# A change to a kernel

A Trainium2 kernel in raw Bass. Each change is traced through the code before it is run; then its result is given, and at the end why.

## The inputs

From the reference program:

~~~python
kernel_name = 'mk_metaformer_d1_conv_nchw256_r2_ce81ca'
~~~

The reference program's inputs, by name, type and shape:

~~~text
x: float32 [4, 128, 32, 32]
L0_conv_offset_w: float32 [27, 128, 3, 3]
L0_conv_offset_b: float32 [27]
L0_conv_dcn_w: float32 [128, 128, 3, 3]
L0_ffn_W_gat: float32 [128, 16]
L0_ffn_att_src: float32 [4, 4]
L0_ffn_att_dst: float32 [4, 4]
L0_ffn_b_gat: float32 [16]
L0_ffn_ln_gamma: float32 [16]
L0_ffn_ln_beta: float32 [16]
L0_ffn_W1: float32 [4, 128, 256]
L0_ffn_b1: float32 [4, 256]
L0_ffn_W2: float32 [4, 256, 128]
L0_ffn_b2: float32 [4, 128]
L0_ffn_edge_index: int32 [2, 524288]
~~~

## The kernel

This version passes the check below. Parts that the changes do not touch are left out, as marked.

~~~python
from contextlib import ExitStack
import concourse.bass as bass
from concourse import mybir
P = 128
ALU = mybir.AluOpType
ACT = mybir.ActivationFunctionType
AX = mybir.AxisListType
F32 = mybir.dt.float32
BF16 = mybir.dt.bfloat16
I32 = mybir.dt.int32
RMAX = bass.bass_isa.ReduceOp.max
class Steps:
    def __init__(self, sem):
        self.sem, self.base, self.n = sem, 0, 0
    def now(self):
        return self.base + self.n
    def add(self, ins):
        ins.then_inc(self.sem, 1)
        self.n += 1
def metaformer(nc, x, offw, offb, dcnw, wgat, att_s, att_d, b_gat, ln_g, ln_b, w1, b1, w2, b2, edges, out,
               general_always=False):
    B, C, H, W = x.shape
    HW = H * W
    M = B * HW
    NT = M // P
    TB = HW // P
    K = 9
    NOFF = 3 * K
    HEADS, NE = att_s.shape
    HE = HEADS * NE
    HID = w1.shape[2]
    NF = HID // P
    EC = edges.shape[1] // P
    SHIFTS = [0, 1, W, W + 1]
    FRONT = W + 1
    EPS_C, EPS_T = 1e-6, 1e-5
    SEG = 256
    NSEG = EC // SEG
    CAP = 64
    PCAP = 16
    PICKED = 104
    OWN = 56
    REST = 96
    SUB = 10
    NSUB = NT // 4
    PC = SUB * NSUB
    ROW = HEADS + HEADS * (NE + 1)
    VAL = HEADS * (NE + 1)
    LO = 64
    assert PC == OWN + REST // 4 and CAP // 8 + 1 == K and EC % SEG == 0 and NSEG * 2 == NT and M == LO * LO and NE == 4
    with ExitStack() as ctx:
        def sb(name, shape, dt=F32):
            return ctx.enter_context(nc.sbuf_tensor(name, shape, dt))
        def sem(name):
            return ctx.enter_context(nc.semaphore(name))
        cells = nc.dram_tensor("cells", [FRONT + M, 4 * C], F32)
        src_rows = nc.dram_tensor("src_rows", [M, ROW], F32)
        dst_rows = nc.dram_tensor("dst_rows", [M, HEADS], F32)
# ... lines 59 to 62 left out
        PH, PW = H + 2, W + 2
        padded = sb("padded", [P, B * PH * PW])
        ringed = padded[:, :].rearrange("p (b y x) -> p b y x", b=B, y=PH)
        onehots = padded[:, 0:4096].bitcast(BF16).rearrange("p (h a j c) -> p h a j c", h=2, a=2, j=LO)
        late_at = [0]
        def late(shape):
            n = 1
            for d in shape[1:]:
                n *= d
            late_at[0] += n
            assert late_at[0] <= B * PH * PW
            flat = padded[:, late_at[0] - n:late_at[0]]
            if len(shape) == 3:
                return flat.rearrange("p (a b) -> p a b", b=shape[2])
            return flat.rearrange("p (a b c) -> p a b c", b=shape[2], c=shape[3])
        arena = sb("arena", [P, 2 * EC + 2 * K * 4 * C])
        edge_i = arena[:, 0:2 * EC].bitcast(I32).rearrange("p (s e) -> p s e", s=2)
        edge_f = edge_i
        cell = arena[:, 2 * EC:].rearrange("p (u k c f) -> p u k c f", u=2, k=K, c=4)
        y_exp = arena[:, 0:NT * NE * C].rearrange("p (i e c) -> p i e c", i=NT, e=NE)
        NSC, NST = 6912, 2 * K * C
        scratch = sb("scratch", [P, NSC])
        samp = scratch[:, NSC - NST:].rearrange("p (u k c) -> p u k c", u=2, k=K)
        ident = sb("ident", [P, P])
        last_row = sb("last_row", [P, P])
        fold = sb("fold", [P, 2, P])
        offw_sb = sb("offw_sb", [P, K, 32])
        dcnw_sb = sb("dcnw_sb", [P, K, C])
        PROJ = HE + 2 * HEADS
        wgat_sb = sb("wgat_sb", [P, PROJ])
        w1_sb = sb("w1_sb", [P, NE, HID])
        w2_sb = sb("w2_sb", [P, NE, NF, C])
        b1_sb = sb("b1_sb", [P, NE, NF])
        b2_sb = sb("b2_sb", [P, NE, C])
        offb_sb = sb("offb_sb", [P, NOFF])
        small = sb("small", [P, 5, HE])
        iota_i = arena[:, 2 * EC:2 * EC + P].bitcast(I32)
        att_products = arena[:, 2 * EC + P:2 * EC + P + HE]
        iota_f = sb("iota_f", [P, P])
        lanes = sb("lanes", [P, LO, CAP // 2], BF16)
        part_i = sb("part_i", [P, 4], I32)
        part_f = sb("part_f", [P, 4])
        zero_bf = sb("zero_bf", [P, 2 * LO], BF16)
        zero_f = sb("zero_f", [P, 320])
        pool_gate = sb("pool_gate", [P, 2])
        dve_gate = sb("dve_gate", [P, 64])
        stats = sb("stats", [P, NT, 6])
        st_a = sb("st_a", [P, 3, NT])
        mean = sb("mean", [P, NT])
        rstd = sb("rstd", [P, NT])
        shift = sb("shift", [P, NT])
        idx_i = sb("idx_i", [P, NT, K], I32)
        corner_w = sb("corner_w", [P, NT, 4, K])
        keys = sb("keys", [P, SEG])
        kept = sb("kept", [P, CAP + 8])
        kept_i = sb("kept_i", [P, 3, CAP], I32)
        kept_lohi = sb("kept_lohi", [P, 2, CAP], BF16)
        pairs1 = sb("pairs1", [P, NSEG * PCAP])
        pairs2 = sb("pairs2", [P, PICKED + 8])
        lost = sb("lost", [P, 2])
        pk_i = sb("pk_i", [P, 4, PC], I32)
        pk_src = sb("pk_src", [P, PC], I32)
        pk_row = sb("pk_row", [P, PC])
        pk_lo = sb("pk_lo", [P, PC])
        pk_hi = sb("pk_hi", [P, PC])
        pk_void = sb("pk_void", [P, PC])
        hist_sb = sb("hist_sb", [P, LO])
        count = sb("count", [P, NT])
        trow = late([P, NT, ROW])
# ... lines 132 to 147 left out
        NR = 4
# ... lines 149 to 153 left out
        sums = late([P, NT, VAL])
        dn = late([P, 6, NT, HEADS])
        score = late([P, NT, NE])
        gate = late([P, NT, NE])
        cmp = scratch[:, 6656:6912].rearrange("p (n i) -> p n i", n=8)
        general_i = sb("general_i", [P, 1], I32)
        GC = 8
        g_edge = sb("g_edge", [P, 2, GC], I32)
        g_int = sb("g_int", [P, 2, GC], I32)
        g_lohi = sb("g_lohi", [P, 2, GC])
        beta_mean = sb("beta_mean", [P, NE])
        act_gate = sb("act_gate", [P, 4])
        off_sb = scratch[:, 0:NT * NOFF].rearrange("p (t c) -> p t c", c=NOFF)
        TK = NT * K
        OROWS = 8
        NCH = H // OROWS
        col_sums = scratch[:, NSC - 2 * OROWS * W - NOFF:NSC - NOFF].rearrange("p (u f) -> p u f", u=2)
        add_taps = scratch[:, NSC - NOFF:NSC]
        (py, px, cy, cx, hy0, hy1, hx0, hx1, mask) = (
            scratch[:, NT * NOFF + n * TK:NT * NOFF + (n + 1) * TK].rearrange("p (t k) -> p t k", k=K) for n in range(9))
        (cy_i, cx_i, by_i, bx_i, bt_i) = (
            scratch[:, NT * NOFF + (9 + n) * TK:NT * NOFF + (10 + n) * TK].bitcast(I32).rearrange("p (t k) -> p t k", k=K)
            for n in range(5))
        bigf = arena[:, NT * NE * C:NT * NE * C + NT * VAL]
        big = bigf[:, :].rearrange("p (i h f) -> p i h f", h=HEADS, f=NE + 1)
        at = NT * NE * C + NT * VAL
        rest = arena[0:32, at:at + 4 * (PICKED - OWN)]
        rest_top = arena[0:32, at + 4 * (PICKED - OWN):at + 4 * (PICKED - OWN) + REST + 8]
        N_ENDS = sum((FRONT > shift) + (shift > 0) for shift in SHIFTS)
        POOL_CONST = 9
        HID_CREDIT = 2
        QUARTER = [range(SUB * e // NE, SUB * (e + 1) // NE) for e in range(NE)]
        banks = [ctx.enter_context(nc.psum_tensor(f"bank{n}", [P, 512], F32)) for n in range(8)]
        x_in = [sem(f"x_in{b}") for b in range(B)]
        w_in, offw_in = sem("w_in"), sem("offw_in")
        ident_ready, ring_ready, pad_ready, add_ready = (sem(n) for n in ("ident_ready", "ring_ready", "pad_ready",
                                                                          "add_ready"))
        cols_done, cols_copied = sem("cols_done"), sem("cols_copied")
        e_in = sem("e_in")
        pool_step = sem("pool_step")
        x_turned, x_copied = sem("x_turned"), sem("x_copied")
        var_ready, root_done = sem("var_ready"), sem("root_done")
        zeros_ready, ends_out = sem("zeros_ready"), sem("ends_out")
        general_known = sem("general_known")
        g_rows_in = [[sem(f"general_{n}_in{u}") for n in ("src", "dst")] for u in range(2)]
        (g_step, g_free, g_edges_in, g_idx, g_lg, g_ex, g_spread, g_used, g_sums, g_gate) = (
            sem("general_" + n) for n in ("step", "free", "edges_in", "idx", "lg", "ex", "spread", "used", "sums",
                                          "gate"))
        normed, n_turned, n_copied = sem("normed"), sem("n_turned"), sem("n_copied")
        cells_out = [sem(f"cells_out{b}") for b in range(B)]
        off_done, off_read, mask_done = sem("off_done"), sem("off_read"), sem("mask_done")
        dve = sem("dve")
        sampled = sem("sampled")
        cells_in = [sem(f"cells_in{s}") for s in range(6)]
        scaled_a, scaled_v, turned, samp_ready, conv_done, conv_read = (
            sem(n) for n in ("scaled_a", "scaled_v", "turned", "samp_ready", "conv_done", "conv_read"))
        hot_ready, hist_done = sem("hot_ready"), sem("hist_done")
        hist_copied = sem("hist_copied")
        t_normed, t_turned, t_copied = sem("t_normed"), sem("t_turned"), sem("t_copied")
        table_in = sem("table_in")
        shift_ready, t_normed_a, w_att_ready = sem("shift_ready"), sem("t_normed_a"), sem("w_att_ready")
        proj_done, rows_ready, rows_out = sem("proj_done"), sem("rows_ready"), sem("rows_out")
        amax_ready, amax_done, last_done = sem("amax_ready"), sem("amax_done"), sem("last_done")
# ... lines 217 to 229 left out
        PARAMS = [(offb_sb[:, :], offb.partition_broadcast(P)), (dcnw_sb[:, :, :], dcnw), (wgat_sb[:, 0:HE], wgat),
# ... lines 231 to 237 left out
        def _(sp):
# ... lines 239 to 274 left out
                with sp.Fori(0, EC // GC) as it:
                    sp.wait_ge(g_free, it + 1)
                    for s in range(2):
                        sp.dma_start(g_edge[:, s, :], edges[s].rearrange("(p e) -> p e", p=P)[:, bass.ds(it * GC, GC)])\
                            .then_inc(g_edges_in, 16)
            for g in range(NT // 4):
                sp.wait_ge(res_copied, g + 1)
                b, h = divmod(g, TB // 4)
                sp.dma_start(out[b].rearrange("c h w -> c (h w)")[:, h * 512:(h + 1) * 512],
                             chan[:, g * 512:(g + 1) * 512]).then_inc(res_out, 16)
            sp.wait_ge(res_out, 16 * (NT // 4))
        @block.gpsimd
        def _(pool):
            st = Steps(pool_step)
            st.add(nc.gpsimd.memset(ident[:, :], 0.0))
            pool.wait_ge(pool_step, st.now())
            nc.gpsimd.affine_select(out=ident[:, :], in_=ident[:, :], compare_op=ALU.not_equal, fill=1.0,
                                    base=0, pattern=[[-1, P]], channel_multiplier=1).then_inc(ident_ready, 1)
            nc.gpsimd.memset(ringed[:, :, ::PH - 1, :], 0.0)
            nc.gpsimd.memset(ringed[:, :, 1:PH - 1, ::PW - 1], 0.0).then_inc(ring_ready, 1)
            st.add(nc.gpsimd.memset(last_row[:, :], 1.0))
            pool.wait_ge(pool_step, st.now())
            st.add(nc.gpsimd.affine_select(out=last_row[:, :], in_=last_row[:, :], compare_op=ALU.is_ge, fill=0.0,
                                           base=-(P - 1), pattern=[[0, P]], channel_multiplier=1))
            st.add(nc.gpsimd.iota(iota_i[:, :], [[1, P]], base=0, channel_multiplier=0))
            st.add(nc.gpsimd.iota(part_i[:, 0:1], [[0, 1]], base=0, channel_multiplier=1))
            st.add(nc.gpsimd.iota(by_i, [[0, B], [P // W, TB], [1, 3], [0, 3]], base=-1, channel_multiplier=0))
            st.add(nc.gpsimd.iota(bx_i, [[0, NT], [0, 3], [1, 3]], base=-1, channel_multiplier=0))
            st.add(nc.gpsimd.iota(bt_i, [[HW, B], [0, TB], [0, K]], base=FRONT, channel_multiplier=0))
            st.add(nc.gpsimd.iota(lanes[:, :, :], [[1, LO], [0, CAP // 2]], base=0, channel_multiplier=0,
                                  allow_small_or_imprecise_dtypes=True))
            assert st.n == POOL_CONST, st.n
            for b in range(B):
                pool.wait_ge(cells_out[b], 64)
            pool.wait_ge(ends_out, 16 * N_ENDS)
            for t in range(NT):
                u = t % 2
                if t % TB == 0:
                    pool.wait_ge(sampled, t // TB + 1)
                for g in range(3):
                    if t >= 2:
                        pool.wait_ge(turned, 3 * (t - 2) + g + 1)
                    for k in range(3 * g, 3 * g + 3):
                        nc.gpsimd.indirect_dma_start(
                            cell[:, u, k, :, :].rearrange("p c f -> p (c f)"), None, cells[:, :],
                            bass.IndirectOffsetOnAxis(ap=idx_i[:, t, k:k + 1], axis=0))\
                            .then_inc(cells_in[3 * u + g], 16)
            pool.wait_ge(amax_ready, 1)
            nc.gpsimd.partition_all_reduce(amax[:, :], amax_p[:, :], P, RMAX).then_inc(amax_done, 1)
            pool.wait_ge(rows_out, 64)
            for p in range(NSUB):
                u = p % 2
                if p == 0:
                    pool.wait_ge(pair_idx_ready, 1)
                if p * SUB < OWN <= (p + 1) * SUB - 1:
                    pool.wait_ge(pair_idx_ready, 2)
                if p >= 2:
                    pool.wait_ge(pair_used, p - 1)
                for c in range(SUB):
                    j = p * SUB + c
                    nc.gpsimd.indirect_dma_start(
                        src_got[:, u, c, :], None, src_rows[:, :],
                        bass.IndirectOffsetOnAxis(ap=pk_src[:, j:j + 1], axis=0)).then_inc(pair_in[u], 16)
                    nc.gpsimd.indirect_dma_start(
                        dst_got[:, u, c, :], None, dst_rows[:, :],
                        bass.IndirectOffsetOnAxis(ap=pk_i[:, 2, j:j + 1], axis=0)).then_inc(pair_in[u], 16)
            pool.wait_ge(lost_ready, 1)
            nc.gpsimd.partition_all_reduce(lost_all[:, :], lost[:, 0:1], P, RMAX).then_inc(lost_done, 1)
            pool.wait_ge(general_known, 1)
            general = pool.value_load(general_i[0:1, 0:1], min_val=0, max_val=1)
            with pool.If(general == 1):
                nc.gpsimd.memset(pool_gate[:, 0:2], 0.0).then_inc(g_gate, 1)
                with pool.Fori(0, EC // GC // 2) as it:
                    for u in range(2):
                        pool.wait_ge(g_idx, 2 * it + u + 1)
                        pool.wait_ge(g_gate, 2 * it + u + 1)
                        nc.gpsimd.tensor_tensor(pool_gate[:, 0:1], ident[:, 0:1], ident[:, 1:2], ALU.add).then_inc(g_gate, 1)
                        for c in range(GC):
                            nc.gpsimd.indirect_dma_start(
                                src_got[:, 0, c, :], None, src_rows[:, :],
                                bass.IndirectOffsetOnAxis(ap=src_idx[:, 0, c:c + 1], axis=0)).then_inc(g_rows_in[u][0], 16)
                            nc.gpsimd.indirect_dma_start(
                                dst_got[:, 0, c, :], None, dst_rows[:, :],
                                bass.IndirectOffsetOnAxis(ap=dst_idx[:, 0, c:c + 1], axis=0)).then_inc(g_rows_in[u][1], 16)
            pool.wait_ge(gates_ready, 1)
            for g in range(NT // 4):
                if g == NT // 4 - 1:
                    pool.wait_ge(y_ready, NE * NSUB + 2)
                for t in range(4 * g, 4 * g + 2):
                    ins = nc.gpsimd.tensor_scalar(y_exp[:, t, 1, :], y_exp[:, t, 1, :], gate[:, t, 1:2], None, ALU.mult)
                ins.then_inc(second_weighed, 1)
        @block.tensor
        def _(pe):
# ... lines 368 to 378 left out
            def add_columns(m):
                pe.wait_ge(cols_copied, m + 1)
                b, j = divmod(m, NCH)
                for q in range(2):
                    o = (2 * j + q) * 32
                    mm = nc.tensor.matmul(banks[4 + b][:, o:o + NOFF], col_sums[0:96, m % 2, q * P:(q + 1) * P],
                                          add_taps[0:96, :], start=True, stop=True)
                mm.then_inc(off_done, 1)
            pe.wait_ge(offw_in, 16)
# ... lines 388 to 413 left out
            pe.wait_ge(off_read, B)
            hist = banks[7][:, 0:2 * LO]
            nc.tensor.matmul(hist, zero_bf[:, :], zero_bf[:, :], start=True, stop=False).then_inc(hist_done, 1)
            def turn(m):
                t, g = divmod(m, 3)
                pe.wait_ge(scaled_a, m + 1)
                pe.wait_ge(scaled_v, m + 1)
                for j in range(3):
                    for c in range(4):
                        mm = nc.tensor.matmul(banks[g][:, j * P:(j + 1) * P], cell[:, t % 2, 3 * g + j, c, :], ident[:, :],
                                              is_transpose=True, start=(c == 0), stop=(c == 3))
                mm.then_inc(turned, 1)
            def weigh(m):
                t, g = divmod(m, 3)
                pe.wait_ge(samp_ready, m + 1)
                if g == 0 and t >= 2:
                    pe.wait_ge(conv_read, t - 1)
                for k in range(3 * g, 3 * g + 3):
                    mm = nc.tensor.matmul(banks[3 + t % 2][:, 0:C], samp[:, t % 2, k, :], dcnw_sb[:, k, :],
                                          start=(k == 0), stop=(k == K - 1))
                if g == 2:
                    mm.then_inc(conv_done, 1)
            for m in range(3 * NT):
# ... lines 437 to 439 left out
                if m % 6 == 5:
                    pe.wait_ge(hot_ready, m // 6 + 1)
                    for c in range(CAP // 2):
                        both = [onehots[:, h, :, :, c].rearrange("p a j -> p (a j)") for h in range(2)]
                        mm = nc.tensor.matmul(hist, both[0], both[1], start=False, stop=False)
                    mm.then_inc(hist_done, 1)
            weigh(3 * NT - 1)
            nc.tensor.matmul(hist, zero_bf[:, :], zero_bf[:, :], start=False, stop=True).then_inc(hist_done, 1)
            pe.wait_ge(w_att_ready, 1)
            for g in range(NT // 4 + 1):
# ... lines 450 to 456 left out
                if g >= 1:
                    pe.wait_ge(t_copied, g)
                    for t in range(4 * g - 4, 4 * g):
                        i = t % (NT // 2)
                        mm = nc.tensor.matmul(banks[2 + t // (NT // 2)][:, i * PROJ:(i + 1) * PROJ],
                                              chan[:, t * P:(t + 1) * P], wgat_sb[:, :], start=True, stop=True)
                    if g % (NT // 8) == 0:
                        mm.then_inc(proj_done, 1)
# ... lines 465 to 468 left out
            pe.wait_ge(rows_ready, 2)
            nc.tensor.matmul(banks[6][:, 0:ROW], last_row[:, :], trow[:, NT - 1, :], start=True, stop=True)\
                .then_inc(last_done, 1)
            half = NT // 2 * VAL
            sum_bank = [banks[0][:, 0:half], banks[1][:, 0:half]]
            for h in range(2):
                pe.wait_ge(t_copied, NT // 4)
                mm = nc.tensor.matmul(sum_bank[h], zero_f[:, 0:P], zero_f[:, 0:half], start=True, stop=False)
            mm.then_inc(spread_used, NR)
            def up(s, e):
                chunk = chan[:, s * 512:(s + 1) * 512]
                for f in range(NF):
                    n = e * NF + f
                    pe.wait_ge(hid_ready, NE * NF * s + n + 1)
                    nc.tensor.matmul(banks[4 + n % 2][:, :], w1_sb[:, e, f * P:(f + 1) * P], chunk,
                                     start=True, stop=True).then_inc(up_done, 1)
            def down(s, e):
                pe.wait_ge(hid_ready, NE * NF * s + (e + 1) * NF + HID_CREDIT)
                pe.wait_ge(y_ready, NE * s + e + 1)
                for q in range(4):
                    for f in range(NF):
                        mm = nc.tensor.matmul(banks[6 + e % 2][:, q * C:(q + 1) * C],
                                              hid[:, (e % 2) * NF + f, q * P:(q + 1) * P], w2_sb[:, e, f, :],
                                              start=(f == 0), stop=(f == NF - 1))
                mm.then_inc(down_done, 1)
            def add_pairs(s, u, e, last=False):
                for col in QUARTER[e]:
                    pe.wait_ge(spread_ready, SUB * s + col + 1)
                    for h in range(2):
                        mm = nc.tensor.matmul(sum_bank[h], lo_hot[:, u, col, :],
                                              spread[:, (u * SUB + col) % NR, h * NT // 2:(h + 1) * NT // 2, :],
                                              start=False, stop=(last and col == SUB - 1))
                    mm.then_inc(sums_done if last and col == SUB - 1 else spread_used, 1)
# ... lines 502 to 506 left out
            def pair_step(p, u):
                for e in range(NE):
                    up(p + 2, e)
                    add_pairs(p, u, e)
                    down(p + 2, e)
# ... lines 512 to 518 left out
            with pe.If(general == 1):
                for h in range(2):
                    mm = nc.tensor.matmul(sum_bank[h], zero_f[:, 0:P], zero_f[:, 0:half], start=True, stop=False)
                mm.then_inc(g_used, NR)
                with pe.Fori(0, EC // GC) as it:
# ... lines 524 to 530 left out
                for h in range(2):
                    mm = nc.tensor.matmul(sum_bank[h], zero_f[:, 0:P], zero_f[:, 0:half], start=False, stop=True)
                mm.then_inc(g_sums, 1)
            for e in range(NE + 1):
# ... lines 535 to 538 left out
            for g in range(NT // 4):
# ... lines 540 to 546 left out
                for q in range(4):
                    t = 4 * g + q
                    parts = [x_tok[:, t, :], y_exp[:, t, 0, :], y_exp[:, t, 1, :]]
                    for n, part in enumerate(parts):
                        mm = nc.tensor.matmul(banks[4 + g % 2][:, q * P:(q + 1) * P], part, ident[:, :],
                                              is_transpose=True, start=(n == 0), stop=(n == len(parts) - 1))
                mm.then_inc(res_turned, 1)
        @block.scalar
        def _(ac):
            def root(v, n):
                ac.wait_ge(var_ready, n)
                nc.scalar.sqrt(v, v).then_inc(root_done, 1)
            def x_tokens(b):
                for g in range(2 * b, 2 * b + 2):
                    ac.wait_ge(x_turned, g + 1)
                    nc.scalar.copy(x_tok[:, 4 * g:4 * g + 4, :], banks[6 + g % 2][:, :]).then_inc(x_copied, 1)
            def std(b):
                root(rstd[:, b * TB:(b + 1) * TB], b + 1)
            def ring_fill(b):
                for h in range(2):
                    g = 2 * b + h
                    ac.wait_ge(n_turned, g + 1)
                    nc.scalar.copy(ringed[:, b, 1 + 16 * h:17 + 16 * h, 1:W + 1],
                                   banks[2 + g % 2][:, :].rearrange("p (y x) -> p y x", x=W)).then_inc(n_copied, 1)
            def columns(b, chunks):
                for j in chunks:
                    m = b * NCH + j
                    ac.wait_ge(cols_done, m + 1)
                    if m >= 2:
                        ac.wait_ge(off_done, m - 1)
                    for kj in range(3):
                        rows = slice(32 * kj, 32 * kj + 32)
                        ins = nc.scalar.copy(col_sums[rows, m % 2, :].rearrange("p (y x) -> p y x", x=W),
                                             banks[m % 2][rows, 0:OROWS * PW].rearrange("p (y x) -> p y x", x=PW)
                                             [:, :, kj:kj + W])
                    ins.then_inc(cols_copied, 1)
            def sigmoid(b):
                ac.wait_ge(off_read, b + 1)
                nc.scalar.activation(mask[:, b * TB:(b + 1) * TB, :], off_sb[:, b * TB:(b + 1) * TB, 2 * K:3 * K],
                                     ACT.Sigmoid).then_inc(mask_done, 1)
# ... lines 587 to 606 left out
            def scale(m):
                t, g = divmod(m, 3)
                u = t % 2
                if m % (3 * TB) == 0:
                    ac.wait_ge(sampled, t // TB + 1)
                ac.wait_ge(cells_in[3 * u + g], 48 * (t // 2 + 1))
                for k in range(3 * g, 3 * g + 3):
                    for c in range(4 if k == K - 1 else 3):
                        ins = nc.scalar.activation(cell[:, u, k, c, :], cell[:, u, k, c, :], ACT.Copy,
                                                   scale=corner_w[:, t, c, k:k + 1])
                ins.then_inc(scaled_a, 1)
            def evict(m):
                t, g = divmod(m, 3)
                ac.wait_ge(turned, m + 1)
                nc.scalar.copy(samp[:, t % 2, 3 * g:3 * g + 3, :], banks[g][:, 0:3 * P]).then_inc(samp_ready, 1)
# ... lines 622 to 627 left out
            def token_std(b):
                root(rstd[:, b * TB:(b + 1) * TB], B + b + 1)
            def token_norm(b):
                ac.wait_ge(shift_ready, b + 1)
                for t in range(b * TB + 4, b * TB + 8):
                    ins = nc.scalar.activation(n_tok[:, t, :], x_tok[:, t, :], ACT.Identity,
                                               scale=rstd[:, t:t + 1], bias=shift[:, t:t + 1])
                ins.then_inc(t_normed_a, 1)
            def token_channels(g):
                ac.wait_ge(t_turned, g + 1)
                nc.scalar.copy(chan[:, g * 512:(g + 1) * 512], banks[g % 2][:, :]).then_inc(t_copied, 1)
# ... lines 639 to 652 left out
            def hidden(s, e):
                for f in range(NF):
                    n = e * NF + f
                    ac.wait_ge(up_done, NE * NF * s + n + 1)
                    nc.scalar.activation(hid[:, (e % 2) * NF + f, :], banks[4 + n % 2][:, :], ACT.Gelu,
                                         bias=b1_sb[:, e, f:f + 1]).then_inc(hid_ready, 1)
            def pair_exp(s):
                ac.wait_ge(pair_lg, s + 1)
                nc.scalar.activation(ex[:, :, :], lg[:, 3, :, :], ACT.Exp).then_inc(pair_ex, 1)
# ... lines 662 to 665 left out
            def pair_step(p, exp_after):
                for e in range(NE):
                    hidden(p + 2, e)
                    if e == exp_after:
                        pair_exp(p + 1)
# ... lines 671 to 688 left out
            def weigh_outputs(g):
                if g == NT // 4 - 1:
                    ac.wait_ge(y_ready, NE * NSUB + 2)
                for t in range(4 * g, 4 * g + 4):
                    for e in ((0,) if t % 4 < 2 else (0, 1)):
                        ins = nc.scalar.activation(y_exp[:, t, e, :], y_exp[:, t, e, :], ACT.Copy, scale=gate[:, t, e:e + 1])
                ins.then_inc(outputs_weighed, 1)
            def evict_results(g):
                ac.wait_ge(res_turned, g + 1)
                nc.scalar.copy(chan[:, g * 512:(g + 1) * 512], banks[4 + g % 2][:, :]).then_inc(res_copied, 1)
# ... lines 699 to 705 left out
        def _(ve):
            st = Steps(dve)
            V = nc.vector
            def done(ins):
                st.add(ins)
                ve.wait_ge(dve, st.now())
            roots = [0]
            def variance(i0, n, eps):
                s = stats[:, i0:i0 + n, :]
                a, d, v = (st_a[:, j, i0:i0 + n] for j in range(3))
                V.tensor_tensor(a, s[:, :, 1], s[:, :, 4], ALU.add)
                V.tensor_tensor(d, s[:, :, 1], s[:, :, 4], ALU.subtract)
                done(V.tensor_tensor(v, s[:, :, 2], s[:, :, 5], ALU.add))
                V.tensor_scalar(mean[:, i0:i0 + n], a, 0.5, None, ALU.mult)
                done(V.tensor_tensor(d, d, d, ALU.mult))
                done(V.scalar_tensor_tensor(out=v, in0=d, scalar=C / 4.0, in1=v, op0=ALU.mult, op1=ALU.add))
                V.tensor_scalar(rstd[:, i0:i0 + n], v, 1.0 / C, eps, ALU.mult, ALU.add).then_inc(var_ready, 1)
                roots[0] += 1
            def inverse(i0, n):
                ve.wait_ge(root_done, roots[0])
                done(V.reciprocal(rstd[:, i0:i0 + n], rstd[:, i0:i0 + n]))
            V.memset(offw_sb[:, :, NOFF:], 0.0).then_inc(pad_ready, 1)
            V.memset(zero_bf[:, :], 0.0)
            V.memset(zero_f[:, :], 0.0).then_inc(zeros_ready, 1)
            V.memset(lost[:, :], 0.0)
            V.memset(x_all[:, 0, :], 0.0)
            V.memset(fold[:, :, :], 0.0)
            done(V.memset(dve_gate[:, :], 0.0))
            ve.wait_ge(ident_ready, 1)
            for h in range(2):
                V.tensor_tensor(fold[:, h, h * LO:(h + 1) * LO], ident[:, 0:LO], ident[:, LO:P], ALU.add)
            done(V.tensor_tensor(add_taps, ident[:, 0:NOFF], ident[:, 32:32 + NOFF], ALU.add))
            V.tensor_tensor(add_taps, add_taps, ident[:, 64:64 + NOFF], ALU.add).then_inc(add_ready, 1)
            for b in range(B):
                for h in range(2):
                    ve.wait_ge(x_copied, 2 * b + h + 1)
                    for q in range(4):
                        t = b * TB + 4 * h + q
                        ins = V.bn_stats(stats[:, t, :], x_tok[:, t, :])
                done(ins)
                variance(b * TB, TB, EPS_C)
                inverse(b * TB, TB)
                for t in range(b * TB, (b + 1) * TB):
                    ins = V.tensor_scalar(n_tok[:, t, :], x_tok[:, t, :], mean[:, t:t + 1], rstd[:, t:t + 1],
                                          ALU.subtract, ALU.mult)
                ins.then_inc(normed, 1)
            ve.wait_ge(pool_step, POOL_CONST)
            V.tensor_copy(iota_f[:, :], iota_i[:, :])
            V.tensor_scalar(part_i[:, 1:2], part_i[:, 0:1], 5, None, ALU.arith_shift_right)
            done(V.tensor_scalar(part_i[:, 2:3], part_i[:, 0:1], W - 1, None, ALU.bitwise_and))
            done(V.tensor_copy(part_f[:, 1:3], part_i[:, 1:3]))
            def sampling(b):
                i = slice(b * TB, (b + 1) * TB)
                ve.wait_ge(off_done, NCH * (b + 1))
                o = banks[4 + b][:, 0:TB * 32].rearrange("p (t c) -> p t c", c=32)[:, :, 0:NOFF]
                st.add(V.tensor_tensor(off_sb[:, i, :], o, offb_sb[:, :].unsqueeze(1).to_broadcast([P, TB, NOFF]), ALU.add))
                V.tensor_scalar(py[:, i, :], by_i[:, i, :], part_f[:, 1:2], None, ALU.add)
                done(V.tensor_scalar(px[:, i, :], bx_i[:, i, :], part_f[:, 2:3], None, ALU.add))
                dyx = off_sb[:, i, 0:2 * K].rearrange("p t (k s) -> p t k s", s=2)
                V.tensor_tensor(py[:, i, :], py[:, i, :], dyx[:, :, :, 0], ALU.add).then_inc(off_read, 1)
                done(V.tensor_tensor(px[:, i, :], px[:, i, :], dyx[:, :, :, 1], ALU.add))
                for q, c in ((py, cy), (px, cx)):
                    ins = V.tensor_scalar(c[:, i, :], q[:, i, :], -0.5, 0.0, ALU.add, ALU.max)
                done(ins)
                V.tensor_scalar(cy_i[:, i, :], cy[:, i, :], float(H - 2), None, ALU.min)
                done(V.tensor_scalar(cx_i[:, i, :], cx[:, i, :], float(W - 2), None, ALU.min))
                V.tensor_copy(cy[:, i, :], cy_i[:, i, :])
                done(V.tensor_copy(cx[:, i, :], cx_i[:, i, :]))
                V.tensor_tensor(py[:, i, :], py[:, i, :], cy[:, i, :], ALU.subtract)
                V.tensor_tensor(px[:, i, :], px[:, i, :], cx[:, i, :], ALU.subtract)
                done(V.scalar_tensor_tensor(out=cy[:, i, :], in0=cy[:, i, :], scalar=float(W), in1=cx[:, i, :],
                                            op0=ALU.mult, op1=ALU.add))
                V.tensor_tensor(idx_i[:, i, :], cy[:, i, :], bt_i[:, i, :], ALU.add)
                for r, h0, h1 in ((py, hy0, hy1), (px, hx0, hx1)):
                    V.tensor_scalar(h0[:, i, :], r[:, i, :], -1.0, 1.0, ALU.mult, ALU.add)
                    ins = V.tensor_scalar(h1[:, i, :], r[:, i, :], -1.0, 2.0, ALU.mult, ALU.add)
                done(ins)
                for r, h0, h1 in ((py, hy0, hy1), (px, hx0, hx1)):
                    V.scalar_tensor_tensor(out=h0[:, i, :], in0=r[:, i, :], scalar=1.0, in1=h0[:, i, :],
                                           op0=ALU.add, op1=ALU.min)
                    ins = V.scalar_tensor_tensor(out=h1[:, i, :], in0=r[:, i, :], scalar=1.0, in1=h1[:, i, :],
                                                 op0=ALU.mult, op1=ALU.min)
                done(ins)
                ve.wait_ge(mask_done, b + 1)
                for h in (hx0, hx1):
                    V.tensor_scalar(h[:, i, :], h[:, i, :], 0.0, None, ALU.max)
                for h in (hy0, hy1):
                    ins = V.scalar_tensor_tensor(out=h[:, i, :], in0=h[:, i, :], scalar=0.0, in1=mask[:, i, :],
                                                 op0=ALU.max, op1=ALU.mult)
                done(ins)
                for c, (hy, hx) in enumerate(((hy0, hx0), (hy0, hx1), (hy1, hx0), (hy1, hx1))):
                    ins = V.tensor_tensor(corner_w[:, i, c, :], hy[:, i, :], hx[:, i, :], ALU.mult)
                done(ins)
                V.tensor_copy(act_gate[:, 2:3], ident[:, 0:1]).then_inc(sampled, 1)
            ve.wait_ge(w_in, 16 * len(PARAMS))
            done(V.tensor_scalar(small[:, 3:5, :], small[:, 3:5, :], 1.0 / HEADS, None, ALU.mult))
            done(V.tensor_reduce(beta_mean[:, :], small[:, 4, :].rearrange("p (h e) -> p e h", e=NE), AX.X, ALU.add))
            for n in range(2):
                done(V.tensor_tensor(att_products, wgat_sb[:, 0:HE], small[:, n, :], ALU.mult))
                done(V.tensor_reduce(wgat_sb[:, HE + n * HEADS:HE + (n + 1) * HEADS],
                                     att_products.rearrange("p (h e) -> p h e", e=NE), AX.X, ALU.add))
            V.tensor_copy(act_gate[:, 3:4], ident[:, 0:1]).then_inc(w_att_ready, 1)
            for b in range(B):
                sampling(b)
            ve.wait_ge(e_in, 32)
            def corner_tap(t, k):
                if k % 3 == 0:
                    ve.wait_ge(cells_in[3 * (t % 2) + k // 3], 48 * (t // 2 + 1))
                if k == K - 1:
                    return
                spot = cell[:, t % 2, k, 3, :]
                ins = V.tensor_scalar(spot, spot, corner_w[:, t, 3, k:k + 1], None, ALU.mult)
                if k % 3 == 2 or k == K - 2:
                    ins.then_inc(scaled_v, 1)
            def residual(t):
                ve.wait_ge(conv_done, t + 1)
                return V.tensor_tensor(x_tok[:, t, :], banks[3 + t % 2][:, 0:C], x_tok[:, t, :], ALU.add)
            for it in range(NT // 2):
                e_src = edge_f[:, 0, it * SEG:(it + 1) * SEG]
                e_dst = edge_f[:, 1, it * SEG:(it + 1) * SEG]
                ka = keys[:, :]
                done(V.tensor_scalar(ka, e_src, float(M - 1), -float(M), ALU.min, ALU.mult))
                done(V.scalar_tensor_tensor(out=ka, in0=ka, scalar=float(M * (M - 1) + 1), in1=e_dst, op0=ALU.add, op1=ALU.add))
                done(V.scalar_tensor_tensor(out=ka, in0=e_dst, scalar=float(M), in1=ka, op0=ALU.is_lt, op1=ALU.mult))
                for rnd in range(CAP // 8 + 1):
                    top = kept[:, 8 * rnd:8 * rnd + 8]
                    st.add(V.max(top, ka))
                    corner_tap(2 * it, rnd)
                    ve.wait_ge(dve, st.now())
                    if rnd < CAP // 8:
                        done(V.match_replace(ka, top, ka, 0.0))
                st.add(V.tensor_scalar(kept_i[:, 0, :], kept[:, 0:CAP], -1.0, None, ALU.add))
                V.tensor_tensor(lost[:, 0:1], lost[:, 0:1], kept[:, CAP:CAP + 1], ALU.max)
                V.scalar_tensor_tensor(out=lost[:, 1:2], in0=kept[:, PCAP:PCAP + 1], scalar=float(M) + 0.5,
                                       in1=lost[:, 1:2], op0=ALU.is_gt, op1=ALU.max)
                V.tensor_copy(pairs1[:, it * PCAP:(it + 1) * PCAP], kept[:, 0:PCAP])
                ve.wait_ge(dve, st.now())
                V.tensor_scalar(kept_i[:, 1, :], kept_i[:, 0, :], LO - 1, None, ALU.bitwise_and)
                st.add(V.tensor_scalar(kept_i[:, 2, :], kept_i[:, 0, :], 6, None, ALU.arith_shift_right))
                if it > 0:
                    residual(2 * it - 1).then_inc(conv_read, 1)
                ve.wait_ge(dve, st.now())
                st.add(V.tensor_copy(kept_lohi[:, :, :], kept_i[:, 1:3, :]))
                for k in range(3):
                    corner_tap(2 * it + 1, k)
                ve.wait_ge(dve, st.now())
                ve.wait_ge(hist_done, it + 1)
                for h in range(2):
                    digits = kept_lohi[:, h, :].rearrange("p (a c) -> p a c", a=2)
                    ins = V.tensor_tensor(onehots[:, h, :, :, :],
                                          lanes[:, :, :].unsqueeze(1).to_broadcast([P, 2, LO, CAP // 2]),
                                          digits.unsqueeze(2).to_broadcast([P, 2, LO, CAP // 2]), ALU.is_equal)
                    if h == 1:
                        ins.then_inc(hot_ready, 1)
                    for k in range(3 * h + 3, 3 * h + 6):
                        corner_tap(2 * it + 1, k)
                residual(2 * it).then_inc(conv_read, 1)
            done(residual(NT - 1))
            ve.wait_ge(hist_done, NT // 2 + 2)
            V.tensor_copy(hist_sb[0:LO, :], banks[7][0:LO, 0:LO])
            V.tensor_copy(hist_sb[LO:P, :], banks[7][LO:P, LO:2 * LO]).then_inc(hist_copied, 1)
            def token_variance(b):
                for t in range(b * TB, (b + 1) * TB):
                    ins = V.bn_stats(stats[:, t, :], x_tok[:, t, :])
                done(ins)
                variance(b * TB, TB, EPS_T)
            ve.wait_ge(cells_out[B - 1], 64)
            token_variance(0)
            for b in range(B):
                i = slice(b * TB, (b + 1) * TB)
                inverse(b * TB, TB)
                V.scalar_tensor_tensor(out=shift[:, i], in0=mean[:, i], scalar=-1.0, in1=rstd[:, i],
                                       op0=ALU.mult, op1=ALU.mult).then_inc(shift_ready, 1)
                for t in range(b * TB, b * TB + 4):
                    ins = V.tensor_scalar(n_tok[:, t, :], x_tok[:, t, :], mean[:, t:t + 1], rstd[:, t:t + 1],
                                          ALU.subtract, ALU.mult)
                ins.then_inc(t_normed, 1)
                if b < B - 1:
                    token_variance(b + 1)
                if b == 0:
                    V.memset(trow[:, :, :], 1.0)
            def token_rows(h):
                i = slice(h * NT // 2, (h + 1) * NT // 2)
                ve.wait_ge(proj_done, h + 1)
                pv = banks[2 + h][:, 0:NT // 2 * PROJ].rearrange("p (i f) -> p i f", f=PROJ)
                h_of = trow[:, i, HEADS:ROW].rearrange("p i (h f) -> p i h f", h=HEADS)[:, :, :, 1:]
                V.tensor_copy(h_of, pv[:, :, 0:HE].rearrange("p i (h e) -> p i h e", e=NE))
                V.tensor_copy(trow[:, i, 0:HEADS], pv[:, :, HE:HE + HEADS])
                st.add(V.tensor_copy(a_dst[:, i, :], pv[:, :, HE + HEADS:PROJ]))
                ve.wait_ge(dve, st.now())
                V.tensor_copy(act_gate[:, 1:2], ident[:, 0:1]).then_inc(rows_ready, 1)
            token_rows(0)
            def pick_pairs(tops, left, r0, n, last):
                for r in range(r0 // 8, (r0 + n) // 8):
                    top = tops[:, 8 * r:8 * r + 8]
                    done(V.max(top, left))
                    done(V.match_replace(left, top, left, 0.0))
                if last:
                    done(V.max(tops[:, r0 + n:r0 + n + 8], left))
# ... lines 905 to 931 left out
            V.tensor_tensor(dn[:, 0, :, :], a_src, a_dst[:, :, :], ALU.add)
            V.tensor_tensor(dn[:, 1, :, :], a_dst[:, :, :], last_tok[:, 0:HEADS].unsqueeze(1).to_broadcast([P, NT, HEADS]), ALU.add)
            done(V.tensor_tensor(dn[:, 2, :, :], a_dst[:, :, :], amax[:, 0:HEADS].unsqueeze(1).to_broadcast([P, NT, HEADS]), ALU.add))
            done(V.scalar_tensor_tensor(out=dn[:, 0:3, :, :], in0=dn[:, 0:3, :, :], scalar=0.2, in1=dn[:, 0:3, :, :],
                                        op0=ALU.mult, op1=ALU.max))
            V.tensor_tensor(dn[:, 0, :, :], dn[:, 0, :, :], dn[:, 2, :, :], ALU.subtract)
            V.tensor_tensor(dn[:, 1, :, :], dn[:, 1, :, :], dn[:, 2, :, :], ALU.subtract).then_inc(dn_ready, 1)
            def one_hots(u, lo, hi, n):
                V.tensor_tensor(lo_hot[:, u, 0:n, :], iota_f[:, :].unsqueeze(1).to_broadcast([P, n, P]),
                                lo.unsqueeze(2).to_broadcast([P, n, P]), ALU.is_equal)
                V.tensor_tensor(hi_hot[:, u, 0:n, :], iota_f[:, 0:NT].unsqueeze(1).to_broadcast([P, n, NT]),
                                hi.unsqueeze(2).to_broadcast([P, n, NT]), ALU.is_equal)
            def exponents(step, sg, dg, n):
                V.tensor_tensor(lg[:, 0, 0:n, :], sg[:, :, 0:HEADS], dg, ALU.add)
                step(V.tensor_tensor(lg[:, 1, 0:n, :], dg, amax[:, 0:HEADS].unsqueeze(1).to_broadcast([P, n, HEADS]), ALU.add))
                step(V.scalar_tensor_tensor(out=lg[:, 0:2, 0:n, :], in0=lg[:, 0:2, 0:n, :], scalar=0.2,
                                            in1=lg[:, 0:2, 0:n, :], op0=ALU.mult, op1=ALU.max))
                return V.tensor_tensor(lg[:, 3, 0:n, :], lg[:, 0, 0:n, :], lg[:, 1, 0:n, :], ALU.subtract)
            def messages(u, sg, n):
                return V.tensor_tensor(val[:, u, 0:n, :].rearrange("p c (h f) -> p c h f", h=HEADS),
                                       sg[:, :, HEADS:ROW].rearrange("p c (h f) -> p c h f", h=HEADS),
                                       ex[:, 0:n, :].unsqueeze(3).to_broadcast([P, n, HEADS, NE + 1]), ALU.mult)
            def spread_column(u, col):
                return V.tensor_tensor(spread[:, (u * SUB + col) % NR, :, :],
                                       hi_hot[:, u, col, :].unsqueeze(2).to_broadcast([P, NT, VAL]),
                                       val[:, u, col, :].unsqueeze(1).to_broadcast([P, NT, VAL]), ALU.mult)
            V.tensor_copy(act_gate[:, 2:3], ident[:, 0:1]).then_inc(y_ready, 1)
            V.tensor_copy(act_gate[:, 3:4], ident[:, 0:1]).then_inc(y_ready, 1)
            def hots(s, u):
                one_hots(u, pk_lo[:, s * SUB:(s + 1) * SUB], pk_hi[:, s * SUB:(s + 1) * SUB], SUB)
            def logits(s, u):
                ve.wait_ge(pair_in[u], 32 * SUB * (s // 2 + 1))
                exponents(done, src_got[:, u, :, :], dst_got[:, u, :, :], SUB).then_inc(pair_lg, 1)
            def weighted(s, u):
                ve.wait_ge(pair_ex, s + 1)
                done(messages(u, src_got[:, u, :, :], SUB))
                V.tensor_copy(act_gate[:, 1:2], ident[:, 0:1]).then_inc(pair_used, 1)
            def spreads(s, u, e):
                for col in QUARTER[e]:
                    ve.wait_ge(spread_used, SUB * s + col + 1)
                    spread_column(u, col).then_inc(spread_ready, 1)
            def outputs(s, e):
                ve.wait_ge(down_done, NE * s + e + 1)
                V.tensor_tensor(y_exp[:, s * 4:(s + 1) * 4, e, :],
                                banks[6 + e % 2][:, :].rearrange("p (q c) -> p q c", q=4),
                                b2_sb[:, e, :].unsqueeze(1).to_broadcast([P, 4, C]), ALU.add).then_inc(y_ready, 1)
            ve.wait_ge(t_turned, NT // 4)
            hots(0, 0)
            pick_pairs(pairs2, pairs1[:, :], OWN, PICKED - OWN, True)
            V.tensor_tensor(lost[:, 0:1], lost[:, 0:1], pairs2[:, PICKED:PICKED + 1], ALU.max).then_inc(picked, 1)
            outputs(0, 0)
# ... lines 983 to 989 left out
            outputs(1, 0)
            pick_pairs(rest_top, rest, 72, 24, True)
            done(V.tensor_tensor(lost[0:32, 0:1], lost[0:32, 0:1], rest_top[:, REST:REST + 1], ALU.max))
            V.tensor_copy(act_gate[:, 1:2], ident[:, 0:1]).then_inc(rest_picked, 1)
# ... lines 994 to 1032 left out
            own, lastw = dn[:, 0, :, :], dn[:, 1, :, :]
            done(V.tensor_tensor(lastw, lastw, count[:, :].unsqueeze(2).to_broadcast([P, NT, HEADS]), ALU.mult))
            rows4 = trow[:, :, HEADS:ROW].rearrange("p i (h f) -> p i h f", h=HEADS)
            last4 = last_tok[:, HEADS:ROW].rearrange("p (h f) -> p h f", h=HEADS)
            F = NE + 1
            for h in range(HEADS):
                V.tensor_tensor(rows4[:, :, h, :], rows4[:, :, h, :], own[:, :, h].unsqueeze(2).to_broadcast([P, NT, F]), ALU.mult)
                ins = V.tensor_tensor(big[:, :, h, :], last4[:, h, :].unsqueeze(1).to_broadcast([P, NT, F]),
                                      lastw[:, :, h].unsqueeze(2).to_broadcast([P, NT, F]), ALU.mult)
            done(ins)
            done(V.tensor_tensor(big, big, rows4, ALU.add))
# ... lines 1044 to 1048 left out
            with ve.If(general == 1):
# ... lines 1050 to 1052 left out
                G_STEPS = 5
                with ve.Fori(0, EC // GC // 2) as it:
                    for u in range(2):
                        gs = Steps(g_step)
                        gs.base = (2 * it + u) * G_STEPS + 1
                        def step(ins):
                            gs.add(ins)
                            ve.wait_ge(g_step, gs.now())
# ... lines 1061 to 1066 left out
                        step(V.tensor_copy(g_lohi[:, :, :], g_int[:, :, :]))
                        V.tensor_scalar(dve_gate[0:1, 0:1], iota_f[0:1, 0:1], 0.0, None, ALU.add).then_inc(g_free, 1)
                        ve.wait_ge(g_used, GC * (2 * it + u) + NR)
                        one_hots(0, g_lohi[:, 0, :], g_lohi[:, 1, :], GC)
# ... lines 1071 to 1091 left out
            t4 = tmp16[:, :, :].rearrange("p i (h e) -> p i h e", e=NE)
            done(V.tensor_tensor(t4, sums4[:, :, :, 1:], den.unsqueeze(3).to_broadcast([P, NT, HEADS, NE]), ALU.mult))
            def vec(n):
                return small[:, n, :].unsqueeze(1).to_broadcast([P, NT, HE])
            done(V.tensor_tensor(tmp16[:, :, :], tmp16[:, :, :], vec(2), ALU.add))
            mu, var = cmp[:, 0, :], cmp[:, 1, :]
            done(V.tensor_reduce(mu, tmp16[:, :, :], AX.X, ALU.add))
            done(V.scalar_tensor_tensor(out=tmp16[:, :, :], in0=mu.unsqueeze(2).to_broadcast([P, NT, HE]), scalar=-1.0 / HE,
                                        in1=tmp16[:, :, :], op0=ALU.mult, op1=ALU.add))
            sq = bigf[:, 0:NT * HE].rearrange("p (i f) -> p i f", f=HE)
# ... lines 1102 to 1106 left out
            done(V.reciprocal(var, var))
            done(V.tensor_tensor(tmp16[:, :, :], tmp16[:, :, :], var.unsqueeze(2).to_broadcast([P, NT, HE]), ALU.mult))
            done(V.tensor_tensor(tmp16[:, :, :], tmp16[:, :, :], vec(3), ALU.mult))
            done(V.tensor_reduce(score[:, :, :], tmp16[:, :, :].rearrange("p i (h e) -> p i e h", e=NE), AX.X, ALU.add))
            done(V.tensor_tensor(score[:, :, :], score[:, :, :], beta_mean[:, :].unsqueeze(1).to_broadcast([P, NT, NE]),
                                 ALU.add))
            top = cmp[:, 2, :]
            V.memset(wins_flat, 0.0)
            done(V.tensor_reduce(top, score[:, :, :], AX.X, ALU.max))
            V.tensor_tensor(gate[:, :, :], score[:, :, :], top.unsqueeze(2).to_broadcast([P, NT, NE]), ALU.subtract)\
                .then_inc(sc_ready, 1)
            wins = wins_flat.rearrange("p (i a b) -> p i a b", a=NE, b=NE)
            for a in range(NE - 1):
                n = NE - 1 - a
                ins = V.tensor_tensor(wins[:, :, a, a + 1:], score[:, :, a].unsqueeze(2).to_broadcast([P, NT, n]),
                                      score[:, :, a + 1:], ALU.is_ge)
            done(ins)
# ... lines 1124 to 1134 left out
            done(V.reciprocal(cmp[:, 5, :], cmp[:, 5, :]))
            done(V.tensor_tensor(gate[:, :, :], gate[:, :, :], cmp[:, 5, :].unsqueeze(2).to_broadcast([P, NT, NE]), ALU.mult))
            V.tensor_copy(act_gate[:, 2:3], ident[:, 0:1]).then_inc(gates_ready, 1)
            for g in range(NT // 4):
# ... lines 1139 to 1148 left out
_INS = ["x", "L0_conv_offset_w", "L0_conv_offset_b", "L0_conv_dcn_w", "L0_ffn_W_gat", "L0_ffn_att_src", "L0_ffn_att_dst",
        "L0_ffn_b_gat", "L0_ffn_ln_gamma", "L0_ffn_ln_beta", "L0_ffn_W1", "L0_ffn_b1", "L0_ffn_W2", "L0_ffn_b2",
        "L0_ffn_edge_index"]
def kernel(**inputs):
# ... lines 1153 to 1158 left out
    for name in _INS:
# ... lines 1160 to 1166 left out
        args.append(nc.dram_tensor(f"in_{name}_dram", a.shape, mb.dt.from_np(a.dtype), kind="ExternalInput").ap())
    args.append(nc.dram_tensor("out_0_dram", inputs["x"].shape, mb.dt.float32, kind="ExternalOutput").ap())
# ... lines 1169 to 1172 left out
~~~

## The check

Each version is built for the chip and then run in the instruction-level simulator with its race detector on. The run must end, and the outputs must be finite and agree with the reference within bounds. A version can fail by a data race, a semaphore race, a deadlock, NaN or inf, wrong values, a read of memory that it has not written, or a refusal by the build. The simulator fills memory that was never written with NaN and refuses most reads of bytes that still belong to an earlier tile.

## Change 1, to the kernel above

~~~diff
--- before.py
+++ after.py
@@ -99,7 +99,6 @@
         iota_i = arena[:, 2 * EC:2 * EC + P].bitcast(I32)
         att_products = arena[:, 2 * EC + P:2 * EC + P + HE]
         iota_f = sb("iota_f", [P, P])
-        lanes = sb("lanes", [P, LO, CAP // 2], BF16)
         part_i = sb("part_i", [P, 4], I32)
         part_f = sb("part_f", [P, 4])
         zero_bf = sb("zero_bf", [P, 2 * LO], BF16)
@@ -180,10 +179,11 @@
         rest = arena[0:32, at:at + 4 * (PICKED - OWN)]
         rest_top = arena[0:32, at + 4 * (PICKED - OWN):at + 4 * (PICKED - OWN) + REST + 8]
         N_ENDS = sum((FRONT > shift) + (shift > 0) for shift in SHIFTS)
-        POOL_CONST = 9
+        POOL_CONST = 8
         HID_CREDIT = 2
         QUARTER = [range(SUB * e // NE, SUB * (e + 1) // NE) for e in range(NE)]
         banks = [ctx.enter_context(nc.psum_tensor(f"bank{n}", [P, 512], F32)) for n in range(8)]
+        lanes = banks[6][:, 0:LO]
         x_in = [sem(f"x_in{b}") for b in range(B)]
         w_in, offw_in = sem("w_in"), sem("offw_in")
         ident_ready, ring_ready, pad_ready, add_ready = (sem(n) for n in ("ident_ready", "ring_ready", "pad_ready",
@@ -301,8 +301,6 @@
             st.add(nc.gpsimd.iota(by_i, [[0, B], [P // W, TB], [1, 3], [0, 3]], base=-1, channel_multiplier=0))
             st.add(nc.gpsimd.iota(bx_i, [[0, NT], [0, 3], [1, 3]], base=-1, channel_multiplier=0))
             st.add(nc.gpsimd.iota(bt_i, [[HW, B], [0, TB], [0, K]], base=FRONT, channel_multiplier=0))
-            st.add(nc.gpsimd.iota(lanes[:, :, :], [[1, LO], [0, CAP // 2]], base=0, channel_multiplier=0,
-                                  allow_small_or_imprecise_dtypes=True))
             assert st.n == POOL_CONST, st.n
             for b in range(B):
                 pool.wait_ge(cells_out[b], 64)
@@ -807,6 +805,7 @@
             V.tensor_copy(act_gate[:, 3:4], ident[:, 0:1]).then_inc(w_att_ready, 1)
             for b in range(B):
                 sampling(b)
+            done(V.tensor_copy(lanes, iota_f[:, 0:LO]))
             ve.wait_ge(e_in, 32)
             def corner_tap(t, k):
                 if k % 3 == 0:
@@ -853,7 +852,7 @@
                 for h in range(2):
                     digits = kept_lohi[:, h, :].rearrange("p (a c) -> p a c", a=2)
                     ins = V.tensor_tensor(onehots[:, h, :, :, :],
-                                          lanes[:, :, :].unsqueeze(1).to_broadcast([P, 2, LO, CAP // 2]),
+                                          lanes.unsqueeze(1).unsqueeze(3).to_broadcast([P, 2, LO, CAP // 2]),
                                           digits.unsqueeze(2).to_broadcast([P, 2, LO, CAP // 2]), ALU.is_equal)
                     if h == 1:
                         ins.then_inc(hot_ready, 1)
~~~

### Trace

1. Hunks in order.
- The SBUF tensor `lanes` [P, 64, 32] BF16 goes, freeing 4096 bytes per partition.
- `POOL_CONST` goes from 9 to 8, and `lanes = banks[6][:, 0:LO]` becomes an F32 view, 256 bytes of PSUM bank 6.
- The Pool `iota` into `lanes` goes, with its `pool_step` increment.
- DVE gains `done(V.tensor_copy(lanes, iota_f[:, 0:LO]))` after the sampling loop, one more `dve` step.
- The one-hot compare reads `lanes.unsqueeze(1).unsqueeze(3)` broadcast to [P, 2, 64, 32].

2. Pool count. The `st.add` calls left are ident memset 1, last_row memset 2, affine_select 3, `iota_i` 4, `part_i` 5, `by_i` 6, `bx_i` 7, `bt_i` 8. The assert holds at 8, and `ve.wait_ge(pool_step, POOL_CONST)` now asks for 8, which covers every remaining constant. No printed wait asks for 9.

3. Shapes. `M == LO * LO` gives 4096 tokens and NT = 32. `ring_fill` moves 16 rows of W from 512 columns, so W = H = 32, HW = 1024, TB = 8 and B = 4. So `banks[4 + b]` spans banks 4 to 7, and bank 6 holds the offsets of image 2. Can the new copy destroy them or meet a PE write?

4. PE side: `add_columns(m)` for b = 2 writes bank 6 with `off_done` increments. `sampling(2)` waits `off_done >= NCH * 3`, with NCH = 4, so 12. `sampling(3)` waits 16, the last column group. MATMULs complete in program order by the Trainium skill's TensorE page, so all bank 6 offset writes are complete before the copy. DVE's own read of `o` is `st.add`ed and covered by the next `done`, long before the copy. The offsets are dead by then.

5. ACT side: `x_tokens` reads `banks[6 + g % 2]` for g = 0 to 7. DVE waits `x_copied` at `2 * b + h + 1`, ending at 8, in the first image loop. So every ACT read of bank 6 and the transpose feeding it are complete before sampling starts. Closed.

6. During the edge loop, it = 0 to 15, DVE reads bank 6. PE `turn` writes banks 0 to 2, `weigh` writes banks 3 and 4, and `hist` uses bank 7, columns 0:128. ACT `evict` reads banks 0 to 2, and `residual` reads 3 and 4 on DVE itself. None is bank 6, so the bank × quadrant collision described on the Trainium skill's PSUM page has no partner. `first_mm` on bank 7 clears only that bank's bits and never data elsewhere. Lines 437-439 are left out and not judged.

7. Next printed writer of bank 6: the `last_done` matmul on `banks[6][:, 0:ROW]` waits `rows_ready` 2. The printed `rows_ready` increment sits in `token_rows`, behind the edge loop on DVE, whose in-loop and later waits retire the compares. `down` writes bank 6 later in PE order still. Projections go to banks 2 and 3. Lines 465-468 are left out. At it = 15 the last lanes read is thus safe from the printed writers.

8. Is the source defined? `iota_f` is filled from `iota_i`, values 0 to 127 on every partition, and is followed by several `done` waits before sampling. All 128 partitions × 64 columns of `lanes` get written before the first compare, and `done` waits for completion, so the same-engine read-after-write is fenced by semaphore.

9. Legality. A copy F32 to F32 in PSUM is a 4-byte write, as required. The compare has one PSUM input (`lanes`) and one SBUF input (`digits`); the PSUM page permits at most one tensor from PSUM on VectorE. Its output `onehots` stays BF16 in SBUF. GpSimd no longer touches `lanes`, so the ban on Pool in PSUM is not met.

10. Access pattern: [P, 64] becomes [P, 1, 64, 1], then steps 0, 1, 0 with counts 2, 64, 32: three free dims, as `digits` has with steps 32, 0, 1. A zero innermost step with three free dims also occurs in `messages`. Element (a, j, c) compares j with digit (a, c), the same as the old iota `[[1, LO], [0, CAP // 2]]`. Integers 0 to 63 are exact in F32 and BF16, so equality gives the same 0 or 1.

11. Added DVE step: `st.now()` is computed in Python, so later waits shift with it. The neighbours, the `sampled` increment and `wait_ge(e_in, 32)`, are unaffected. The lost 2x mode costs time only; `hot_ready` still counts 16 and `hist_done` keeps its protocol.

12. Weighing: no printed line gives a fault. The riskiest access is the copy into bank 6, which held image 2's offsets; `ve.wait_ge(off_done, NCH * (b + 1))` with DVE's own `done` closes the front, and `rows_ready` 2 closes the end against the printed writers. A pass is forecast, with a small remainder for the left-out PE lines.

Verdict before the run: it passes the check (chance of passing: 90 in 100).

### Result

The version passed the check. It also gave the right result on a Trainium2 chip.

## Why change 1 passed

A near version failed with a data race:

~~~text
PsumBankConflict: PSUM bank conflict (core 0): DVE WRITE(bank5) and the earlier PE WRITE(bank5) both use PSUM bank 5, partitions 0-31, and nothing orders them: the earlier instruction is PE instruction #76 and engine DVE is only synchronized with PE instructions through #69.
Prior Instruction I-1893 :  PE Matmult out=[dt.float32@bank5_set+32:[[512, 128], [1, 27]]] in=[dt.float32@scratch_set+6885:[[6912, 96], [1, 27]], dt.float32@scratch_set+6501:[[6912, 96], [1, 128]]] start_tensor_calc=True stop_tensor_calc=True tile_size=(128, 128) tile_position=(0, 0)  update:S[off_done]++1
[cut]
~~~

From that version to this one:

~~~diff
--- before.py
+++ after.py
@@ -184,5 +184,5 @@
         QUARTER = [range(SUB * e // NE, SUB * (e + 1) // NE) for e in range(NE)]
         banks = [ctx.enter_context(nc.psum_tensor(f"bank{n}", [P, 512], F32)) for n in range(8)]
-        lanes = banks[5][:, 0:LO]
+        lanes = banks[6][:, 0:LO]
         x_in = [sem(f"x_in{b}") for b in range(B)]
         w_in, offw_in = sem("w_in"), sem("offw_in")
@@ -750,5 +750,4 @@
             ve.wait_ge(pool_step, POOL_CONST)
             V.tensor_copy(iota_f[:, :], iota_i[:, :])
-            V.tensor_copy(lanes, iota_i[:, 0:LO])
             V.tensor_scalar(part_i[:, 1:2], part_i[:, 0:1], 5, None, ALU.arith_shift_right)
             done(V.tensor_scalar(part_i[:, 2:3], part_i[:, 0:1], W - 1, None, ALU.bitwise_and))
@@ -807,4 +806,5 @@
             for b in range(B):
                 sampling(b)
+            done(V.tensor_copy(lanes, iota_f[:, 0:LO]))
             ve.wait_ge(e_in, 32)
             def corner_tap(t, k):
~~~

The place most likely to break is the write of `lanes` into a bank that PE also uses for offset columns: `add_columns(m)` writes `banks[4 + b]` for b = 0 to 3, so bank 6 belongs to image 2. The copy now stands after all calls of `sampling(b)`. Each call runs `ve.wait_ge(off_done, NCH * (b + 1))`, with NCH = 4. The last asks for 16, and each increment rides on the last matmul of its `add_columns`, so all offset writes are complete. DVE's own read of the offsets has retired too. The next printed PE writer of bank 6, the `last_row` matmul, waits `rows_ready` 2, behind the edge loop.

The near version wrote `lanes` in bank 5 right after the `iota_f` copy, before any `off_done` wait. The message names PE #76, writing `bank5_set+32` with an `off_done` update: m = 4, q = 1. DVE was synchronized only through #69. Moving the copy past `sampling` supplies the order. The bank number alone would likely not, since bank 6 takes offsets too (not run). Even if it were ordered ahead of those matmuls, image 1's offsets would have overwritten columns 0 to 26 and 32 to 58 of `lanes` (not run).

The deciding rule, one bank and quadrant must not be used by two unordered engines, comes from the message and the skill's PSUM page.

The trace in hindsight. Step 4 decided it: `off_done` at 16, reached inside `sampling(3)`, puts every offset matmul before the copy, and the copy was correctly placed after it. Step 5 closed the ACT reads of bank 6 at `x_copied` 8, and step 7 the next printed writer. Steps 6 and 7 left the omitted PE lines open; the pass settles that these give no fault the checker sees. Step 10 compared the zero-step PSUM operand only with an SBUF one in `messages`; the build, the simulator pass and the correct chip result bear it out.

To carry over. When a constant is moved into a PSUM bank that a matmul used earlier, check that the write follows a wait covering the last matmul into that bank, and that no later writer comes before the constant's last read.
